# A change to a kernel

A Trainium2 kernel in raw Bass. Each change is traced through the code before it is run; then its result is given, and at the end why.

## The inputs

From the reference program:

~~~python
kernel_name = 'mk_adj_preln_d1_adj_r2_024428'
_drawn_inputs = setup_inputs
def setup_inputs(seed: int=0):
    np.random.seed(seed)
    _w = jnp.asarray
    def _rec_inputs():
        import jax
        import jax.numpy as jnp
        _gk = jax.random.key(seed)
        x = -0.0002928 + 1 * jax.random.normal(jax.random.fold_in(_gk, 1), (8, 1024, 256), jnp.float32)
        _a = jax.random.bernoulli(jax.random.fold_in(_gk, 2), 0.015625, (8, 1024, 1024))
        _a = jnp.logical_or(_a, jnp.swapaxes(_a, -1, -2))
        _a = jnp.logical_or(_a, jnp.eye(1024, dtype=bool))
        adj = _a.astype(jnp.int32)
        return (x, adj)
    x, adj = _rec_inputs()
    def _L0_gnn_setup():
        import jax, jax.numpy as jnp
        import numpy as np
        L = 3
        D = 256
        B, N = (8, 512)
        EPS = 1e-05
        def layernorm(x, gamma, beta):
            mu = jnp.mean(x, axis=-1, keepdims=True)
            var = jnp.var(x, axis=-1, keepdims=True)
            return (x - mu) * jax.lax.rsqrt(var + EPS) * gamma + beta
        key = jax.random.key(seed)
        ks = jax.random.split(key, 12)
        s = 1.0 / np.sqrt(D)
        node_features = jax.random.normal(ks[0], (B, N, D), dtype=jnp.float32)
        adjacency_matrix = jax.random.randint(ks[1], (B, N, N), 0, 2, dtype=jnp.int32)
        return {'node_features': node_features, 'adjacency_matrix': adjacency_matrix, 'attn_w': jax.random.normal(ks[2], (L, 2 * D), dtype=jnp.float32) * (1.0 / np.sqrt(2 * D)), 'attn_b': jax.random.normal(ks[3], (L,), dtype=jnp.float32) * 0.01, 'W1': jax.random.normal(ks[4], (L, D, 4 * D), dtype=jnp.float32) * s, 'b1': jnp.zeros((L, 4 * D), dtype=jnp.float32), 'W2': jax.random.normal(ks[5], (L, 4 * D, D), dtype=jnp.float32) * (1.0 / np.sqrt(4 * D)), 'b2': jnp.zeros((L, D), dtype=jnp.float32), 'g1': jnp.ones((L, D), dtype=jnp.float32), 'beta1': jnp.zeros((L, D), dtype=jnp.float32), 'g2': jnp.ones((L, D), dtype=jnp.float32), 'beta2': jnp.zeros((L, D), dtype=jnp.float32)}
    _L0_gnn_all = _L0_gnn_setup()
    _L0_gnn_in = {k: v for k, v in _L0_gnn_all.items() if k in ('attn_w', 'attn_b', 'W1', 'b1', 'W2', 'b2', 'g1', 'beta1', 'g2', 'beta2')}
    del _L0_gnn_all
    return {'x': x, 'adj': adj, 'L0_gnn_attn_w': _L0_gnn_in['attn_w'], 'L0_gnn_attn_b': _L0_gnn_in['attn_b'], 'L0_gnn_W1': _L0_gnn_in['W1'], 'L0_gnn_b1': _L0_gnn_in['b1'], 'L0_gnn_W2': _L0_gnn_in['W2'], 'L0_gnn_b2': _L0_gnn_in['b2'], 'L0_gnn_g1': _L0_gnn_in['g1'], 'L0_gnn_beta1': _L0_gnn_in['beta1'], 'L0_gnn_g2': _L0_gnn_in['g2'], 'L0_gnn_beta2': _L0_gnn_in['beta2']}
def setup_inputs(seed=0):
    import zlib
    import numpy as np
    out = dict(_drawn_inputs(seed))
    spreads = {'L0_gnn_b1': (0.0, 0.1),
     'L0_gnn_b2': (0.0, 0.1),
     'L0_gnn_g1': (1.0, 0.2),
     'L0_gnn_beta1': (0.0, 0.1),
     'L0_gnn_g2': (1.0, 0.2),
     'L0_gnn_beta2': (0.0, 0.1)}
    factors = {'L0_gnn_attn_b': 192.224}
    for name, (base, spread) in spreads.items():
        noise = np.random.default_rng([zlib.crc32(name.encode()), seed]).standard_normal(out[name].shape)
        drawn = base * np.exp(spread * noise) if base else spread * noise
        out[name] = jnp.asarray(drawn.astype(out[name].dtype))
    for name, factor in factors.items():
        out[name] = (out[name] * factor).astype(out[name].dtype)
    return out
~~~

## The kernel

This version passes the check below. Parts that the changes do not touch are left out, as marked.

~~~python
import concourse.bass as bass
from concourse import mybir
from contextlib import ExitStack
def gnn_kernel(nc, x, adj, attn_w, attn_b, W1, b1, W2, b2, g1, beta1, g2, beta2, out):
    f32, f16, bf16 = mybir.dt.float32, mybir.dt.float16, mybir.dt.bfloat16
    i32, u8 = mybir.dt.int32, mybir.dt.uint8
    ALU, ACT, AX = mybir.AluOpType, mybir.ActivationFunctionType, mybir.AxisListType
    RMAX = bass.bass_isa.ReduceOp.max
    B, N, D = x.shape
    L, F = b1.shape
    P = 128
    NT, DT, FT = N // P, D // P, F // P
    NC, CT = 2, NT // 2
    CN = CT * P
    PAIRS = B // 2
    EPS, SLOPE = 1e-5, 0.2
    OUTSIDE = -3.0e38
    PSCALE = 128.0
    WN = DT * F
    x_v = x.rearrange("b (t p) d -> b p t d", p=P)
    out_v = out.rearrange("b (t p) d -> b p t d", p=P)
    adj_v = adj.rearrange("b (t p) n -> b t p n", p=P)
    W1_v = W1.rearrange("l (c p) f -> l p c f", p=P)
    W2_v = W2.rearrange("l (c p) d -> l p c d", p=P)
    halves_dram = nc.dram_tensor("weight_halves", [L, P, 4 * WN], f16, kind="Internal").ap()
    ctx = ExitStack()
    with ctx:
        def sb(name, shape, dt):
            return ctx.enter_context(nc.sbuf_tensor(name, shape, dt))
        def sem(name):
            return ctx.enter_context(nc.semaphore(name))
        X = [sb(f"X{s}", [P, NT, D], f32) for s in range(2)]
        XH = [sb(f"XH{s}", [P, NT, D + 1], f16) for s in range(2)]
        XL = [sb(f"XL{s}", [P, NT, D], f16) for s in range(2)]
        BIAS = [sb(f"BIAS{s}", [P, NT, N], bf16) for s in range(2)]
        MASK = [sb(f"MASK{s}", [P, NT, N], u8) for s in range(2)]
        PH = sb("PH", [P, NT, N], f16)
        PL = sb("PL", [P, NT, N], f16)
        HTH = sb("HTH", [P, DT, CN], f16)
        HTL = sb("HTL", [P, DT, CN], f16)
        GR = 4
        GH = sb("GH", [P, GR, CN], f16)
        GL = sb("GL", [P, GR, CN], f16)
        WS = sb("WS", [P, 4, WN], f16)
        ER = 5
        E = sb("E", [P, ER, N], f32)
        US = sb("US", [P, N], f32)
        ADJ = sb("ADJ", [P, 2, N], i32)
        XO = sb("XO", [P, CT, D], f32)
        ROWS = sb("ROWS", [P, 6, L * D], f32)
        G1, BB, G2, BE2, WI, WJ = range(6)
        B1 = sb("B1", [P, L * FT], f32)
        GB1 = sb("GB1", [P, 2, L * DT], f32)
        AB = sb("AB", [P, L], f32)
        AB2 = sb("AB2", [P, 1], f32)
        XN = ADJ[:, :, :].bitcast(f32).rearrange("p a n -> p (a n)").rearrange("p (t d) -> p t d", d=D)
        IDF = sb("IDF", [P, P], f32)
        IDB = sb("IDB", [P, P], bf16)
        KP = 3 * 2 * NT
        SEL = sb("SEL", [KP, 2 * NT, P], bf16)
        NHALF = sb("NHALF", [P, CT], f32)
        JUNKN = sb("JUNKN", [P, N], bf16)
        JUNK = [JUNKN[:, 2 * D * i:2 * D * (i + 1)].bitcast(f32) for i in range(2)]
        DIAG = sb("DIAG", [P, P], f32)
        SI = [sb(f"SI{s}", [P, NT], f32) for s in range(2)]
        SJ = [sb(f"SJ{s}", [P, NT], f32) for s in range(2)]
        SJS = [sb(f"SJS{s}", [P, NT], f32) for s in range(2)]
        MX = sb("MX", [P, NT], f32)
        T1 = sb("T1", [P, NT], f32)
        T2 = sb("T2", [P, NT], f32)
        UV = sb("UV", [P, 2, NT], f32)
        REST = sb("REST", [P, 2, NT], f32)
        PARTW = sb("PARTW", [P, P], bf16)
        PARTS = PARTW[:, 0:KP].rearrange("p (a b c) -> p a b c", a=3, b=2)
        PT = sb("PT", [KP, P], bf16)
        RC = sb("RC", [P, NT], f32)
        BN = sb("BN", [P, NT, 6], f32)
        MV = sb("MV", [P, NT, 2], f32)
        MVB = sb("MVB", [P, NT, 2], f32)
        VE = sb("VE", [P, CT], f32)
        EPSC = sb("EPSC", [P, CT], f32)
        RS = sb("RS", [P, NT], f32)
        RSB = sb("RSB", [P, NT], f32)
        NMR = sb("NMR", [P, NT], f32)
        NMB = sb("NMB", [P, NT], f32)
        MAXES = sb("MAXES", [P, 7], f32)
        MAXED = sb("MAXED", [P, 7], f32)
        BOUND = sb("BOUND", [P, 5], f32)
        K = 10 + DT
        AW1, AW2, AH, AG, AXN, AXE, D1, D2, AB_, ABN, GS = range(11)
        LC = sb("LC", [P, L * K], f32)
        VC = sb("VC", [P, K], f32)
        SC = sb("SC", [P, K], f32)
        SB1 = sb("SB1", [P, FT], f32)
        VW = sb("VW", [P, 2, D], f32)
        AX0 = sb("AX0", [P, 1], f32)
        INV = sb("INV", [P, 5], f32)
        R = ctx.enter_context(nc.psum_tensor("R", [P, 4 * 512], f32))
        FB = [ctx.enter_context(nc.psum_tensor(f"FB{i}", [P, 512], f32)) for i in range(2)]
        AC = [ctx.enter_context(nc.psum_tensor(f"AC{i}", [P, 512], f32)) for i in range(2)]
        RU, RV = R[:, 0:N], R[:, N:2 * N]
        RT = R[:, N:N + P // 2].bitcast(bf16)
        RM = [R[:, N + 512 * i:N + 512 * i + 512].bitcast(bf16) for i in range(2)]
        const_in, const_ready = sem("const_in"), sem("const_ready")
        raw_in, maxes_ready, maxed, halves_ready, halves_out = (
            sem(n) for n in ("raw_in", "maxes_ready", "maxed", "halves_ready", "halves_out"))
        w1_in, w2_in = sem("w1_in"), sem("w2_in")
        x_in = [sem(f"x_in{s}") for s in range(2)]
        adj_in = [sem(f"adj_in{i}") for i in range(2)]
        adj_used, bias_ready, mask_turned, mask_ready = (
            sem(n) for n in ("adj_used", "bias_ready", "mask_turned", "mask_ready"))
        batch_var, batch_rstd, batch_norm = sem("batch_var"), sem("batch_rstd"), sem("batch_norm")
        batch_relu, xn_in, beta_done = sem("batch_relu"), sem("xn_in"), sem("beta_done")
        batch_scored, sp_steps = sem("batch_scored"), sem("sp_steps")
        xo_in, xo_sum, out_done = sem("xo_in"), sem("xo_sum"), sem("out_done")
        acc_full, acc_free = sem("acc_full"), sem("acc_free")
        f_full, f_free = sem("f_full"), sem("f_free")
        var_ready, rstd_ready = sem("var_ready"), sem("rstd_ready")
        nmr_ready, n_ready, r_ready, scored = (
            sem(k) for k in ("nmr_ready", "n_ready", "r_ready", "scored"))
        ht_hi = sem("ht_hi")
        g_hi, ff2_done = sem("g_hi"), sem("ff2_done")
        x_final, x_hi, x_lo = sem("x_final"), sem("x_hi"), sem("x_lo")
        parts_ready, parts_turned, turned_ready, rows_ready = (
            sem(n) for n in ("parts_ready", "parts_turned", "turned_ready", "rows_ready"))
        exps, e_max, u_copied = sem("exps"), sem("e_max"), sem("u_copied")
        p_f, p_hi, p_lo = sem("p_f"), sem("p_hi"), sem("p_lo")
        v_chain, a_chain, g_chain = sem("v_chain"), sem("a_chain"), sem("g_chain")
        ACC_N, FB_N = NT - 2 + 2 * NC, 2 + NC * (DT + FT)
        FULL_N, FF1_N = NT + NC, NC * (DT + FT)
        CONSTS = 11
        def h_use(c, d):
            return 2 + (DT + FT) * c + d
        def f_use(c, f):
            return 2 + (DT + FT) * c + DT + f
        WIDE = f_use(0, 4)
        def f_bank(i):
            return FB[i % 2] if i < WIDE or i % 4 < 2 else R[:, 512 * (i % 2):512 * (i % 2) + 512]
        def f_before(i):
            return (i - 2 if i < WIDE + 2 else i - 4) + 1 + 2
        VWB = E[:, 4, 0:L * D]
        FF_N = NC * FT
        def need(eng, s, v):
            if not (isinstance(v, int) and v <= 0):
                eng.wait_ge(s, v)
        def row(k, l):
            return ROWS[:, k, bass.ds(l * D, D)]
        def steps(eng, body):
            with eng.Fori(0, PAIRS) as p:
                with eng.Fori(0, L - 1) as l:
                    body(p, l, L * p + l, False)
                body(p, L - 1, L * p + (L - 1), True)
        block = ctx.enter_context(nc.Block())
        @block.sync
        def _(sp):
            for k, t in ((G1, g1), (BB, beta1), (G2, g2), (BE2, beta2)):
                sp.dma_start(ROWS[:, k, :], t.rearrange("l d -> (l d)").partition_broadcast(P)).then_inc(const_in, 16)
            sp.dma_start(VWB[:, :], b2.rearrange("l d -> (l d)").partition_broadcast(P)).then_inc(const_in, 16)
            for k, c in ((WI, 0), (WJ, D)):
                sp.dma_start(ROWS[:, k, :].rearrange("p (l d) -> p l d", l=L),
                             attn_w[:, c:c + D].partition_broadcast(P)).then_inc(const_in, 16)
            with nc.allow_non_contiguous_dma(reason="a few kilobytes of biases, once"):
                sp.dma_start(B1[:, :].rearrange("p (l f) -> p l f", l=L),
                             b1.rearrange("l (f p) -> p l f", p=P)).then_inc(const_in, 16)
                for k, t in ((0, g1), (1, beta1)):
                    sp.dma_start(GB1[:, k, :].rearrange("p (l c) -> p l c", l=L),
                                 t.rearrange("l (c p) -> p l c", p=P)).then_inc(const_in, 16)
            sp.dma_start(AB[:, :], attn_b.partition_broadcast(P)).then_inc(const_in, 16)
            def load_adj(v, b, free=0):
                for r in range(NT):
                    if r >= free:
                        need(sp, adj_used, NT * v + r - 1)
                    sp.dma_start(ADJ[:, r % 2, :], adj_v[b, r]).then_inc(adj_in[r % 2], 16)
            for l in range(L):
                need(sp, halves_ready, l)
                sp.dma_start(E[:, 0:2, :], W1_v[l]).then_inc(raw_in, 16)
                sp.dma_start(E[:, 2:4, :].rearrange("p a (c d) -> p (a c) d", d=D), W2_v[l]).then_inc(raw_in, 16)
                if l == 0:
                    for s in range(2):
                        sp.dma_start(X[s][:, :, :], x_v[s]).then_inc(x_in[s], 16)
                if l >= 1:
                    sp.wait_ge(halves_ready, l)
                    sp.dma_start(halves_dram[l - 1], (PH if l % 2 else PL)[:, :, :]).then_inc(halves_out, 16)
            sp.wait_ge(halves_ready, L)
            sp.dma_start(halves_dram[L - 1], (PH if L % 2 else PL)[:, :, :]).then_inc(halves_out, 16)
            sp.wait_ge(halves_out, 16 * L)
            for s in range(2):
                load_adj(s, s)
            def body(p, l, it, last):
                need(sp, f_free, 2 * FB_N * it + 2)
                sp.dma_start(WS[:, 0:2, :], halves_dram[bass.ds(l, 1), :, 0:2 * WN]).then_inc(w1_in, 16)
                need(sp, ff2_done, 2 * FF_N * it + GR)
                sp.dma_start(WS[:, 2:4, :], halves_dram[bass.ds(l, 1), :, 2 * WN:4 * WN]).then_inc(w2_in, 16)
                if last:
                    nxt = (p + 1) % PAIRS
                    for s in range(2):
                        def load_xo(c):
                            sp.wait_ge(out_done, 16 * (2 * (2 * p + s) + c) + 16)
                            sp.dma_start(XO[:, :, :], x_v[bass.ds(2 * p + s, 1), :,
                                                          CT * c:CT * c + CT, :]).then_inc(xo_in, 16)
                        def store_xo(c):
                            sp.wait_ge(xo_sum, 2 * (2 * p + s) + c + 1)
                            sp.dma_start(out_v[bass.ds(2 * p + s, 1), :, CT * c:CT * c + CT, :],
                                         XO[:, :, :]).then_inc(out_done, 16)
                        load_xo(0)
                        sp.wait_ge(batch_scored, 2 * p + s + 2)
                        sp.sem_inc(sp_steps, 1)
                        sp.wait_ge(x_final, 2 * it + 1 + 2 * s)
                        load_adj(2 * p + s + 2, bass.ds(2 * nxt + s, 1), free=2)
                        sp.wait_ge(adj_used, NT * (2 * p + s + 3))
                        sp.dma_start(XN, x_v[bass.ds(2 * nxt + s, 1)]).then_inc(xn_in, 16)
                        store_xo(0)
                        load_xo(1)
                        store_xo(1)
# ... lines 215 to 218 left out
        def _(pool):
            n = [0]
            def link(ins):
                n[0] += 1
                ins.then_inc(g_chain, 1)
                pool.wait_ge(g_chain, n[0])
# ... lines 225 to 237 left out
            for l in range(L):
                pool.wait_ge(maxes_ready, l + 1)
                pool.partition_all_reduce(MAXED[:, :], MAXES[:, :], P, RMAX).then_inc(maxed, 1)
            def rstd(mv, rs, c, ready, n_ready, done):
                pool.wait_ge(ready, n_ready)
                link(pool.tensor_tensor(VE[:, :], mv[:, CT * c:CT * c + CT, 1], EPSC[:, :], ALU.add))
                pool.tensor_tensor(rs[:, CT * c:CT * c + CT], VE[:, :], NHALF[:, :], ALU.pow).then_inc(done, 1)
                pool.wait_ge(done, n_ready)
            def spread_row(k, l):
                return row(k, l).unsqueeze(1).to_broadcast([P, CT, D])
            def batch(v):
                need(pool, batch_relu, NC * v)
                for c in range(NC):
                    rstd(MVB, RSB, c, batch_var, NC * v + c + 1, batch_rstd)
# ... lines 252 to 254 left out
            def p_lower(k, j):
                pool.wait_ge(p_hi, NT * k + j + 1)
                pool.tensor_tensor(PL[:, j, :], E[:, j % ER, :], PH[:, j, :], ALU.subtract).then_inc(p_lo, 1)
            for j in range(NT):
                p_lower(0, j)
            def body(p, l, it, last):
                pool.sem_clear(g_chain)
                n[0] = 0
                for s in range(2):
                    U = 2 * it + s
                    def affine(c, ready, n_ready, g, b, done):
                        xs = X[s][:, CT * c:CT * c + CT, :]
                        pool.wait_ge(ready, n_ready)
                        pool.sem_inc(g_chain, 1)
                        n[0] += 1
                        link(pool.tensor_tensor(xs, xs, spread_row(g, l), ALU.mult))
                        ins = pool.tensor_tensor(xs, xs, spread_row(b, l), ALU.add)
                        if done is None:
                            link(ins)
                        else:
                            ins.then_inc(done, 1)
                    def finished(c):
                        affine(c, scored, 2 * U + c + 1, G2, BE2, x_final if c == NC - 1 and not last else None)
                        if last:
                            done = 2 * (2 * p + s) + c
                            pool.wait_ge(xo_in, 16 * done + 16)
                            pool.tensor_tensor(XO[:, :, :], XO[:, :, :], X[s][:, CT * c:CT * c + CT, :],
                                               ALU.add).then_inc(xo_sum, 1)
                    rstd(MV, RS, 0, var_ready, 4 * U + 1, rstd_ready)
                    rstd(MV, RS, 1, var_ready, 4 * U + 2, rstd_ready)
                    affine(0, f_full, FF1_N * U + DT, G1, BB, r_ready)
                    for j in range(0, 4):
                        p_lower(U + 1, j)
                    rstd(MV, RS, 0, var_ready, 4 * U + 3, rstd_ready)
                    affine(1, f_full, FF1_N * U + (DT + FT) + DT, G1, BB, r_ready)
                    if last:
                        finished(0)
                    for j in range(4, 8):
                        p_lower(U + 1, j)
                    rstd(MV, RS, 1, var_ready, 4 * U + 4, rstd_ready)
                    if last:
                        batch(2 * p + s + 2)
                    else:
                        finished(0)
                        finished(1)
            steps(pool, body)
        @block.scalar
        def _(act):
            n = [0]
            def link(ins):
                n[0] += 1
                ins.then_inc(a_chain, 1)
                act.wait_ge(a_chain, n[0])
            PCOL = AB2[:, 0:1]
            def x_upper(s, k, ax):
                act.wait_ge(x_final, k + 1)
                act.activation(XH[s][:, :, D:D + 1], ax.unsqueeze(1).to_broadcast([P, NT, 1]), ACT.Copy)
                act.activation(XH[s][:, :, 0:D], X[s][:, :, :], ACT.Copy, scale=ax).then_inc(x_hi, 1)
            def batch_rows(v, rows):
                for c in range(NC):
                    act.wait_ge(batch_norm, NC * v + c + 1)
                    for t in range(CT * c, CT * c + CT):
                        ins = act.activation(rows[:, t, :], rows[:, t, :], ACT.Relu,
                                             bias=NMB[:, t:t + 1], scale=RSB[:, t:t + 1])
                    ins.then_inc(batch_relu, 1)
            def batch_mask(s, v, js):
                for j in js:
                    act.wait_ge(mask_turned, NT * v + j + 1)
                    act.activation(MASK[s][:, j, :], RM[j % 2], ACT.Relu, bias=PCOL).then_inc(mask_ready, 1)
            def copy_u(k):
                act.wait_ge(rows_ready, 2 * k + 2)
                need(act, e_max, NT * k)
                act.activation(US[:, :], RU, ACT.Copy).then_inc(u_copied, 1)
            def exp_tile(s, k, j):
                act.wait_ge(e_max, NT * k + j + 1)
                act.activation(E[:, j % ER, :], E[:, j % ER, :], ACT.Exp, bias=SJ[s][:, j:j + 1]).then_inc(exps, 1)
            def p_upper(k, j):
                act.wait_ge(p_f, NT * k + j + 1)
                act.activation(PH[:, j, :], E[:, j % ER, :], ACT.Copy).then_inc(p_hi, 1)
            act.wait_ge(const_in, 16 * CONSTS)
            act.wait_ge(const_ready, 5)
            for v in range(2):
                batch_rows(v, X[v])
                act.wait_ge(batch_relu, NC * v + NC)
                act.sem_inc(x_final, 1)
            act.wait_ge(batch_relu, NC * 2)
            x_upper(0, 0, AX0[:, :])
            for v in range(2):
                batch_mask(v, v, range(NT))
            copy_u(0)
            for js in (range(0, 4), range(4, 8)):
                for j in js:
                    exp_tile(0, 0, j)
                for j in js:
                    p_upper(0, j)
            def body(p, l, it, last):
                act.sem_clear(a_chain)
                n[0] = 0
                act.wait_ge(ff2_done, 2 * FF_N * it + GR)
                act.activation(SB1[:, :], B1[:, bass.ds(l * FT, FT)], ACT.Copy)
                link(act.activation(SC[:, :], LC[:, bass.ds(l * K, K)], ACT.Copy))
                for s in range(2):
                    U, o = 2 * it + s, 1 - s
                    def normed(c):
                        act.wait_ge(nmr_ready, 2 * U + c + 1)
                        for t in range(CT * c, CT * c + CT):
                            ins = act.activation(X[s][:, t, :], X[s][:, t, :], ACT.Identity,
                                                 bias=NMR[:, t:t + 1], scale=RS[:, t:t + 1])
                        ins.then_inc(n_ready, 1)
                    def ht_upper(c, d):
                        act.wait_ge(f_full, FF1_N * U + (DT + FT) * c + d + 1)
                        act.activation(HTH[:, d, :], f_bank(h_use(c, d))[:, :], ACT.Copy,
                                       scale=SC[:, GS + d:GS + d + 1]).then_inc(ht_hi, 1)
                    def gelu(c, f):
                        k = FT * c + f
                        act.wait_ge(f_full, FF1_N * U + (DT + FT) * c + DT + f + 1)
                        fb = f_bank(f_use(c, f))
                        link(act.activation(fb[:, :], fb[:, :], ACT.Gelu,
                                            bias=SB1[:, f:f + 1], scale=SC[:, D1:D1 + 1]))
                        act.wait_ge(ff2_done, FF_N * U + k + 1)
                        act.activation(GH[:, k % GR, :], fb[:, :], ACT.Copy,
                                       scale=SC[:, AG:AG + 1]).then_inc(g_hi, 1)
                    normed(0)
                    ht_upper(0, 0)
# ... lines 379 to 409 left out
                    if last:
                        batch_rows(2 * p + s + 2, XN)
                        act.wait_ge(xo_sum, 2 * (2 * p + s) + 2)
                        act.wait_ge(batch_relu, NC * (2 * p + s + 3))
                        act.activation(X[s][:, :, :], XN, ACT.Copy).then_inc(x_final, 1)
            steps(act, body)
        @block.tensor
        def _(pe):
            def turn_parts(k, half, masks):
                pe.wait_ge(parts_ready, 2 * k + half + 1)
                if half == 0:
                    need(pe, e_max, NT * k)
                    if not (isinstance(k, int) and k == 0):
                        pe.wait_ge(f_free, FB_N * (k - 1) + 2)
                    need(pe, mask_ready, masks)
                pe.transpose(RT, PARTW[:, :], IDB[:, :]).then_inc(parts_turned, 1)
            def spread(k, half):
                pe.wait_ge(turned_ready, 2 * k + half + 1)
                for q in range(2 * NT if half else NT):
                    ins = pe.matmul(R[:, q * P:(q + 1) * P], SEL[:, q, :], PT[:, :], start=True, stop=True)
                ins.then_inc(rows_ready, 1)
            def batch_mask(s, v, k, j):
                if j == 0:
                    pe.wait_ge(bias_ready, NT * v + NT)
                    need(pe, e_max, NT * k)
                need(pe, mask_ready, NT * v + j - 1)
                for r in range(NT):
                    ins = pe.transpose(RM[j % 2][:, r * P:(r + 1) * P], BIAS[s][:, r, j * P:(j + 1) * P], IDB[:, :])
                ins.then_inc(mask_turned, 1)
            pe.wait_ge(const_ready, 5)
            pe.wait_ge(const_in, 16 * CONSTS)
            for l in range(L):
                pe.wait_ge(raw_in, 32 * (l + 1))
                for f in range(FT):
                    for d in range(DT):
                        ins = pe.matmul(FB[0][:, f:f + 1], E[:, d, f * P:(f + 1) * P],
                                        GB1[:, 1, DT * l + d:DT * l + d + 1], start=(d == 0), stop=(d == DT - 1))
                ins.then_inc(beta_done, 1)
            for v in range(2):
                for j in range(NT):
                    batch_mask(v, v, 0, j)
            for half in range(2):
                turn_parts(0, half, NT * 2)
                spread(0, half)
            def body(p, l, it, last):
                for s in range(2):
                    U = 2 * it + s
                    def attend(t):
# ... lines 458 to 462 left out
                        if t < 2:
                            pe.wait_ge(f_free, FB_N * U + t + 1)
                        else:
                            pe.wait_ge(acc_free, ACC_N * U + t - 1)
                        ac = (FB if t < 2 else AC)[t % 2]
                        for j in range(NT):
                            ph, pl = PH[:, j, t * P:(t + 1) * P], PL[:, j, t * P:(t + 1) * P]
# ... lines 470 to 475 left out
                    def turn_h(c, d):
                        if d == 0:
                            pe.wait_ge(n_ready, 2 * U + c + 1)
                        i = h_use(c, d)
                        pe.wait_ge(f_free, FB_N * U + f_before(i))
                        for t in range(CT):
                            ins = pe.transpose(f_bank(i)[:, t * P:(t + 1) * P],
                                               X[s][:, CT * c + t, d * P:(d + 1) * P], IDF[:, :])
                        ins.then_inc(f_full, 1)
                    def first(c, f):
# ... lines 486 to 492 left out
                        else:
                            pe.wait_ge(f_free, FB_N * U + max(f_before(i), f_use(c, 0) + 2))
                        for d in range(DT):
                            cols = slice(d * F + f * P, d * F + (f + 1) * P)
# ... lines 497 to 560 left out
        def _(dve):
            n = [0]
            def mark(ins):
                n[0] += 1
                ins.then_inc(v_chain, 1)
                return n[0]
            def after(m):
                dve.wait_ge(v_chain, m)
            def link(ins):
                after(mark(ins))
            def split_parts():
                link(dve.tensor_copy(PARTS[:, 0], UV[:, :, :]))
                link(dve.tensor_tensor(REST[:, :, :], UV[:, :, :], PARTS[:, 0], ALU.subtract))
                link(dve.tensor_copy(PARTS[:, 1], REST[:, :, :]))
                link(dve.tensor_tensor(REST[:, :, :], REST[:, :, :], PARTS[:, 1], ALU.subtract))
                dve.tensor_copy(PARTS[:, 2], REST[:, :, :]).then_inc(parts_ready, 1)
            def node_parts(s, k):
                need(dve, parts_turned, 2 * k)
                link(dve.tensor_copy(UV[:, 0, :], SJ[s][:, :]))
                split_parts()
            def turned(k, half):
                dve.wait_ge(parts_turned, 2 * k + half + 1)
                dve.tensor_copy(PT[:, :], RT[0:KP, :]).then_inc(turned_ready, 1)
            def row_max(s, k, t):
                link(dve.tensor_tensor_reduce(JUNKN[:, :], RU, BIAS[s][:, t, :], 1.0, OUTSIDE, ALU.add, ALU.max,
                                              MX[:, t:t + 1]))
            def row_parts(s, k, ab):
                link(dve.tensor_scalar(T1[:, :], SI[s][:, :], ab, None, ALU.add))
                link(dve.tensor_tensor(T2[:, :], T1[:, :], MX[:, :], ALU.add))
                link(dve.scalar_tensor_tensor(T2[:, :], T2[:, :], SLOPE, T2[:, :], ALU.mult, ALU.max))
                dve.tensor_tensor(UV[:, 0, :], T1[:, :], T2[:, :], ALU.subtract)
                link(dve.scalar_tensor_tensor(UV[:, 1, :], T1[:, :], SLOPE, T2[:, :], ALU.mult, ALU.subtract))
                split_parts()
            def larger(s, k, j):
                if j == 0:
                    dve.wait_ge(u_copied, k + 1)
                if j == 0 or j >= ER:
                    dve.wait_ge(p_lo, NT * k + ER + max(j - ER + 1, 0))
                dve.scalar_tensor_tensor(E[:, j % ER, :], RV, SJS[s][:, j:j + 1], US[:, :], ALU.add,
                                         ALU.max).then_inc(e_max, 1)
            def masked(s, k, j):
                dve.wait_ge(exps, NT * k + j + 1)
                dve.scalar_tensor_tensor(E[:, j % ER, :], E[:, j % ER, :], 1.0, MASK[s][:, j, :], ALU.min,
                                         ALU.mult).then_inc(p_f, 1)
            def scores(s, t, rows, used):
                for k, to in ((0, SI), (1, SJ)):
                    if used[k]:
                        after(used[k])
                    used[k] = mark(dve.tensor_tensor_reduce(JUNK[k], rows[:, t, :], VW[:, k, :], 1.0, 0.0, ALU.mult,
                                                            ALU.add, to[s][:, t:t + 1]))
            def scores_end(s, c, done=None):
                after(n[0])
                cs = slice(CT * c, CT * c + CT)
                ins = dve.tensor_scalar(SJS[s][:, cs], SJ[s][:, cs], SLOPE - 1.0, None, ALU.mult)
                if done is None:
                    link(ins)
                else:
                    ins.then_inc(done, 1)
            def node_scores(s, c, rows, done=None):
                used = [n[0], n[0]]
                for t in range(CT * c, CT * c + CT):
                    scores(s, t, rows, used)
                scores_end(s, c, done)
            def x_lower(s, k, ax):
                dve.wait_ge(x_hi, k + 1)
                dve.scalar_tensor_tensor(XL[s][:, :, :], X[s][:, :, :], ax, XH[s][:, :, 0:D],
                                         ALU.mult, ALU.subtract).then_inc(x_lo, 1)
            def batch_bias(s, v, r):
                dve.wait_ge(adj_in[r % 2], 16 * (NT // 2) * v + 16 * (r // 2 + 1))
                link(dve.tensor_scalar(BIAS[s][:, r, :], ADJ[:, r % 2, :], 0.0, OUTSIDE, ALU.is_le, ALU.mult))
                blk = slice(r * P, (r + 1) * P)
                dve.tensor_tensor(DIAG[:, :], ADJ[:, r % 2, blk], IDF[:, :], ALU.add).then_inc(adj_used, 1)
                dve.wait_ge(adj_used, NT * v + r + 1)
                dve.tensor_scalar(BIAS[s][:, r, blk], DIAG[:, :], 0.0, OUTSIDE, ALU.is_le,
                                  ALU.mult).then_inc(bias_ready, 1)
            def batch_stats(v, rows):
                for c in range(NC):
                    ts = range(CT * c, CT * c + CT)
                    for t in ts:
                        m = mark(dve.bn_stats(BN[:, t, :], rows[:, t, :]))
                    after(m)
                    for t in ts:
                        ins = dve.bn_aggr(MVB[:, t, :], BN[:, t, :])
                    ins.then_inc(batch_var, 1)
            def batch_shift(v):
                need(dve, batch_relu, NC * v)
                for c in range(NC):
                    cs = slice(CT * c, CT * c + CT)
                    dve.wait_ge(batch_rstd, NC * v + c + 1)
                    dve.scalar_tensor_tensor(NMB[:, cs], MVB[:, cs, 0], -1.0, RSB[:, cs], ALU.mult,
                                             ALU.mult).then_inc(batch_norm, 1)
            def batch_scores(s, v, rows):
                for c in range(NC):
                    dve.wait_ge(batch_relu, NC * v + c + 1)
                    node_scores(s, c, rows, batch_scored if c == NC - 1 else None)
            dve.memset(AB2[:, :], PSCALE).then_inc(v_chain, 1)
            n[0] += 1
            dve.sem_inc(acc_free, 2)
            dve.sem_inc(f_free, 2)
            dve.sem_inc(ff2_done, GR)
            dve.sem_inc(p_lo, ER)
            link(dve.memset(UV[:, :, :], 0.0))
            link(dve.memset(PARTW[:, :], 0.0))
            link(dve.memset(AX0[:, :], 2.0 ** 9))
            dve.wait_ge(const_in, 16 * CONSTS)
            dve.wait_ge(const_ready, 5)
            for l in range(L):
                dve.wait_ge(raw_in, 32 * (l + 1))
                if l:
                    dve.wait_ge(maxed, l)
                w1, w2 = (E[:, 2 * a:2 * a + 2, :].rearrange("p a n -> p (a n)") for a in range(2))
                def at(k, l=l):
                    return LC[:, K * l + k:K * l + k + 1]
                def biggest(k, src):
                    return dve.tensor_reduce(MAXES[:, k:k + 1], src, AX.X, ALU.max, apply_absolute_value=True)
                biggest(0, w1)
                biggest(1, w2)
                biggest(2, row(G1, l))
                biggest(3, row(BB, l))
                biggest(4, B1[:, FT * l:FT * l + FT])
                biggest(5, row(G2, l))
                biggest(6, row(BE2, l)).then_inc(maxes_ready, 1)
                dve.wait_ge(maxed, l + 1)
                root = float(D) ** 0.5
                link(dve.tensor_copy(BOUND[:, 0:2], MAXED[:, 0:2]))
                link(dve.scalar_tensor_tensor(BOUND[:, AH:AH + 1], MAXED[:, 2:3], root, MAXED[:, 3:4],
                                              ALU.mult, ALU.add))
                link(dve.scalar_tensor_tensor(BOUND[:, AXN:AXN + 1], MAXED[:, 5:6], root, MAXED[:, 6:7],
                                              ALU.mult, ALU.add))
                link(dve.scalar_tensor_tensor(BOUND[:, AG:AG + 1], BOUND[:, AH:AH + 1], float(D), MAXED[:, 0:1],
                                              ALU.mult, ALU.mult))
                link(dve.tensor_tensor(BOUND[:, AG:AG + 1], BOUND[:, AG:AG + 1], MAXED[:, 4:5], ALU.add))
                link(dve.tensor_scalar(BOUND[:, :], BOUND[:, :], 1e-12, None, ALU.max))
                link(dve.tensor_scalar(BOUND[:, AXN:AXN + 1], BOUND[:, AXN:AXN + 1], 0.25, None, ALU.max))
                link(dve.tensor_scalar(BOUND[:, :].bitcast(i32), BOUND[:, :].bitcast(i32), 0x7F800000, None,
                                       ALU.bitwise_and))
                link(dve.reciprocal(INV[:, :], BOUND[:, :]))
                sc = LC[:, K * l:K * l + 5]
                link(dve.tensor_scalar(sc, INV[:, :], 2.0 ** 13, None, ALU.mult))
                if l == L - 1:
                    link(dve.tensor_copy(at(AXN), AX0[:, :]))
                link(dve.tensor_copy(at(AXE), at(AXN, l - 1) if l else AX0[:, :]))
                link(dve.tensor_tensor(at(D1), at(AW1), at(AH), ALU.mult))
                link(dve.tensor_tensor(at(D2), at(AW2), at(AG), ALU.mult))
                link(dve.reciprocal(at(D1), at(D1)))
                link(dve.reciprocal(at(D2), at(D2)))
                link(dve.tensor_scalar(LC[:, K * l + GS:K * l + GS + DT], GB1[:, 0, DT * l:DT * l + DT], at(AH),
                                       None, ALU.mult))
                dve.wait_ge(beta_done, l + 1)
                b1l = B1[:, FT * l:FT * l + FT]
                link(dve.tensor_tensor(b1l, b1l, FB[0][:, 0:FT], ALU.add))
                ST = PL if l % 2 else PH
                if l >= 2:
                    dve.wait_ge(halves_out, 16 * (l - 1))
                for a, w in enumerate((w1, w2)):
                    hi, lo = (ST[:, 4 * a + 2 * h:4 * a + 2 * h + 2, :].rearrange("p a n -> p (a n)")
                              for h in range(2))
                    link(dve.tensor_scalar(hi, w, sc[:, a:a + 1], None, ALU.mult))
                    link(dve.scalar_tensor_tensor(lo, w, sc[:, a:a + 1], hi, ALU.mult, ALU.subtract))
                dve.sem_inc(halves_ready, 1)
            link(dve.tensor_tensor(ROWS[:, BB, :], ROWS[:, BB, :], VWB, ALU.add))
            for l in range(1, L):
                for k in (WI, WJ):
                    link(dve.tensor_tensor_reduce(JUNK[0], row(k, l), row(BE2, l - 1), 1.0, 0.0, ALU.mult, ALU.add,
                                                  RC[:, 0:1]))
                    link(dve.tensor_tensor(AB[:, l:l + 1], AB[:, l:l + 1], RC[:, 0:1], ALU.add))
                    link(dve.tensor_tensor(row(k, l), row(k, l), row(G2, l - 1), ALU.mult))
            for l in range(L):
                link(dve.tensor_copy(LC[:, K * l + AB_:K * l + AB_ + 1], AB[:, l:l + 1]))
                link(dve.tensor_copy(LC[:, K * l + ABN:K * l + ABN + 1], AB[:, (l + 1) % L:(l + 1) % L + 1]))
            link(dve.tensor_copy(VW[:, :, :], ROWS[:, WI:WJ + 1, 0:D]))
            for v in range(2):
# ... lines 733 to 737 left out
            for v in range(2):
                for r in range(NT):
                    batch_bias(v, v, r)
            x_lower(0, 0, AX0[:, :])
            node_parts(0, 0)
            turned(0, 0)
            dve.wait_ge(rows_ready, 1)
            for t in range(NT):
                row_max(0, 0, t)
            row_parts(0, 0, AB[:, 0:1])
            turned(0, 1)
            dve.wait_ge(mask_ready, NT * 2)
            dve.wait_ge(halves_out, 16 * L)
            for js in (range(0, 4), range(4, 8)):
                for j in js:
                    larger(0, 0, j)
                for j in js:
                    masked(0, 0, j)
            def body(p, l, it, last):
                dve.sem_clear(v_chain)
                n[0] = 0
                dve.wait_ge(f_free, 2 * FB_N * it + 2)
                dve.tensor_copy(VC[:, :], LC[:, bass.ds(l * K, K)])
                link(dve.tensor_copy(VW[:, :, :], ROWS[:, WI:WJ + 1, bass.ds(0 if last else (l + 1) * D, D)]))
                for s in range(2):
                    U, o = 2 * it + s, 1 - s
                    k = U + 1
                    ab = VC[:, AB_:AB_ + 1] if s == 0 else VC[:, ABN:ABN + 1]
                    def stats(t, attend=False):
                        if attend:
                            if t < 2:
                                dve.wait_ge(f_free, FB_N * U + t + 3)
                            else:
                                dve.wait_ge(acc_free, ACC_N * U + t + 1)
                        return mark(dve.bn_stats(BN[:, t, :], X[s][:, t, :]))
                    def aggregate(t, m):
                        after(m)
                        ins = dve.bn_aggr(MV[:, t, :], BN[:, t, :])
                        if t % CT == CT - 1:
                            ins.then_inc(var_ready, 1)
                    def attended(t):
                        ac = (FB if t < 2 else AC)[t % 2]
                        dve.wait_ge(acc_full, FULL_N * U + t + 1)
                        m = mark(dve.reciprocal(RC[:, t:t + 1], ac[:, D:D + 1]))
                        b = stats(t - 1, True) if t % CT else None
                        after(m)
                        dve.scalar_tensor_tensor(X[s][:, t, :], ac[:, 0:D], RC[:, t:t + 1], X[s][:, t, :],
                                                 ALU.mult, ALU.add).then_inc(f_free if t < 2 else acc_free, 1)
                        if b:
                            aggregate(t - 1, b)
                        if t % CT == CT - 1:
                            aggregate(t, stats(t, True))
                    def shift(c):
                        cs = slice(CT * c, CT * c + CT)
                        dve.wait_ge(rstd_ready, 4 * U + c + 1)
                        dve.scalar_tensor_tensor(NMR[:, cs], MV[:, cs, 0], -1.0, RS[:, cs], ALU.mult,
                                                 ALU.mult).then_inc(nmr_ready, 1)
                    def ht_lower(c, d):
                        dve.wait_ge(ht_hi, 4 * U + 2 * c + d + 1)
                        dve.scalar_tensor_tensor(HTL[:, d, :], f_bank(h_use(c, d))[:, :], VC[:, GS + d:GS + d + 1],
                                                 HTH[:, d, :], ALU.mult, ALU.subtract).then_inc(f_free, 1)
                    def gelu_lower(c, f):
                        g = FT * c + f
                        dve.wait_ge(g_hi, FF_N * U + g + 1)
                        dve.scalar_tensor_tensor(GL[:, g % GR, :], f_bank(f_use(c, f))[:, :], VC[:, AG:AG + 1],
                                                 GH[:, g % GR, :], ALU.mult, ALU.subtract).then_inc(f_free, 1)
                    def fed(c):
                        dve.wait_ge(r_ready, 2 * U + c + 1)
                        for q in range(CT):
                            t = CT * c + q
                            if q == 0:
                                dve.wait_ge(acc_full, FULL_N * U + NT + c + 1)
                            if q == 2:
                                dve.wait_ge(ff2_done, FF_N * U + FT * (c + 1) + GR)
                            ins = dve.scalar_tensor_tensor(X[s][:, t, :], AC[q // 2][:, (q % 2) * D:(q % 2 + 1) * D],
                                                           VC[:, D2:D2 + 1], X[s][:, t, :], ALU.mult, ALU.add)
                            if q % 2:
                                ins.then_inc(acc_free, 1)
                    def fed_stats(c):
                        dve.wait_ge(acc_free, ACC_N * U + NT + 2 * c + 2)
                        ms = [stats(CT * c + q) for q in range(CT)]
                        for q in range(CT):
                            aggregate(CT * c + q, ms[q])
                    def tail_rows(c):
                        dve.wait_ge(rstd_ready, 4 * U + 3 + c)
                        for t in range(CT * c, CT * c + CT):
                            ins = dve.tensor_scalar(X[s][:, t, :], X[s][:, t, :], MV[:, t, 0:1], RS[:, t:t + 1],
                                                    ALU.subtract, ALU.mult)
                            if t < CT * c + CT - 1 or not last:
                                at = mark(ins)
                            else:
                                ins.then_inc(scored, 1)
                        return [0 if last else at, 0 if last else at]
                    def tail_scores(t, used):
                        if not last:
                            scores(s, t, X[s], used)
                            if t % CT == CT - 1:
                                scores_end(s, t // CT, scored)
                    def new_bias(r):
                        if last:
                            batch_bias(s, 2 * p + s + 2, r)
# ... lines 839 to 865 left out
                    gelu_lower(0, 3)
                    dve.wait_ge(mask_ready, NT * (2 * p + 2) + (NT if last and s else 0))
                    shift(1)
                    larger(o, k, 0)
# ... lines 870 to 920 left out
                    if last:
# ... lines 922 to 926 left out
                        dve.wait_ge(xo_in, 16 * (2 * (2 * p + s) + 2))
                        dve.tensor_tensor(XO[:, :, :], XO[:, :, :], xs, ALU.add).then_inc(xo_sum, 1)
                        batch_scores(s, 2 * p + s + 2, XN)
                    else:
# ... lines 931 to 933 left out
_INS = ['x', 'adj', 'L0_gnn_attn_w', 'L0_gnn_attn_b', 'L0_gnn_W1', 'L0_gnn_b1', 'L0_gnn_W2', 'L0_gnn_b2',
        'L0_gnn_g1', 'L0_gnn_beta1', 'L0_gnn_g2', 'L0_gnn_beta2']
_OUTS = [((8, 1024, 256), 'float32')]
def kernel(**inputs):
# ... lines 938 to 943 left out
    for name in _INS:
        a = _np.ascontiguousarray(inputs[name])
        arrays[f"in_{name}_dram"] = a
        args.append(nc.dram_tensor(f"in_{name}_dram", a.shape, _mybir.dt.from_np(a.dtype), kind="ExternalInput").ap())
    for i, (shape, dtype) in enumerate(_OUTS):
        dt = _mybir.dt.from_np(_np.dtype(dtype))
        args.append(nc.dram_tensor(f"out_{i}_dram", shape, dt, kind="ExternalOutput").ap())
# ... lines 951 to 955 left out
~~~

## The check

Each version is built for the chip and then run in the instruction-level simulator with its race detector on. The run must end, and the outputs must be finite and agree with the reference within bounds. A version can fail by a data race, a semaphore race, a deadlock, NaN or inf, wrong values, a read of memory that it has not written, or a refusal by the build. The simulator fills memory that was never written with NaN and refuses most reads of bytes that still belong to an earlier tile. The race detector takes semaphore waits and drains, with what follows from them, as order. Queue order serves between TensorE's matmuls and transposes, except in the row-tile case below; on another engine it does not order a compute instruction's write after an earlier compute instruction's read, whatever the distance. It also counts as data races, when nothing orders them, two engines on one PSUM bank and 32-partition quadrant, reads included; two matmuls from different row tiles of one tiling mode into one bank and quadrant; and two Pool instructions in which different Q7 cores both read or both write the same 16 partitions, the cores being counted from each operand's start partition. A wait on an engine's compute instruction covers its earlier compute instructions. Most reads of SBUF or PSUM bytes last written under another tensor's name are refused, padding included.

## Change 1, to the kernel above

~~~diff
--- before.py
+++ after.py
@@ -53,6 +53,8 @@
         GB1 = sb("GB1", [P, 2, L * DT], f32)
         AB = sb("AB", [P, L], f32)
         AB2 = sb("AB2", [P, 1], f32)
+        RAW = [E[:, 0:4, :].rearrange("p a n -> p (a n)"),
+               BIAS[0][:, :, :].rearrange("p a n -> p (a n)").bitcast(f32)]
         XN = ADJ[:, :, :].bitcast(f32).rearrange("p a n -> p (a n)").rearrange("p (t d) -> p t d", d=D)
         IDF = sb("IDF", [P, P], f32)
         IDB = sb("IDB", [P, P], bf16)
@@ -102,8 +104,9 @@
         RT = R[:, N:N + P // 2].bitcast(bf16)
         RM = [R[:, N + 512 * i:N + 512 * i + 512].bitcast(bf16) for i in range(2)]
         const_in, const_ready = sem("const_in"), sem("const_ready")
-        raw_in, maxes_ready, maxed, halves_ready, halves_out = (
-            sem(n) for n in ("raw_in", "maxes_ready", "maxed", "halves_ready", "halves_out"))
+        raw_in = [sem(f"raw_in{i}") for i in range(2)]
+        maxes_ready, maxed, halves_ready, halves_out = (
+            sem(n) for n in ("maxes_ready", "maxed", "halves_ready", "halves_out"))
         w1_in, w2_in = sem("w1_in"), sem("w2_in")
         x_in = [sem(f"x_in{s}") for s in range(2)]
         adj_in = [sem(f"adj_in{i}") for i in range(2)]
@@ -111,6 +114,7 @@
             sem(n) for n in ("adj_used", "bias_ready", "mask_turned", "mask_ready"))
         batch_var, batch_rstd, batch_norm = sem("batch_var"), sem("batch_rstd"), sem("batch_norm")
         batch_relu, xn_in, beta_done = sem("batch_relu"), sem("xn_in"), sem("beta_done")
+        scales_ready, w_hi = sem("scales_ready"), sem("w_hi")
         batch_scored, sp_steps = sem("batch_scored"), sem("sp_steps")
         xo_in, xo_sum, out_done = sem("xo_in"), sem("xo_sum"), sem("out_done")
         acc_full, acc_free = sem("acc_full"), sem("acc_free")
@@ -140,6 +144,8 @@
             return (i - 2 if i < WIDE + 2 else i - 4) + 1 + 2
         VWB = E[:, 4, 0:L * D]
         FF_N = NC * FT
+        def half_place(l, a, h):
+            return (PL if l % 2 else PH)[:, 4 * a + 2 * h:4 * a + 2 * h + 2, :].rearrange("p a n -> p (a n)")
         def need(eng, s, v):
             if not (isinstance(v, int) and v <= 0):
                 eng.wait_ge(s, v)
@@ -166,26 +172,30 @@
                     sp.dma_start(GB1[:, k, :].rearrange("p (l c) -> p l c", l=L),
                                  t.rearrange("l (c p) -> p l c", p=P)).then_inc(const_in, 16)
             sp.dma_start(AB[:, :], attn_b.partition_broadcast(P)).then_inc(const_in, 16)
-            def load_adj(v, b, free=0):
-                for r in range(NT):
+            def load_adj(v, b, free=0, tiles=range(NT)):
+                for r in tiles:
                     if r >= free:
                         need(sp, adj_used, NT * v + r - 1)
                     sp.dma_start(ADJ[:, r % 2, :], adj_v[b, r]).then_inc(adj_in[r % 2], 16)
+            def store_halves(l):
+                sp.wait_ge(halves_ready, l + 1)
+                sp.dma_start(halves_dram[l], (PL if l % 2 else PH)[:, :, :]).then_inc(halves_out, 16)
             for l in range(L):
-                need(sp, halves_ready, l)
-                sp.dma_start(E[:, 0:2, :], W1_v[l]).then_inc(raw_in, 16)
-                sp.dma_start(E[:, 2:4, :].rearrange("p a (c d) -> p (a c) d", d=D), W2_v[l]).then_inc(raw_in, 16)
-                if l == 0:
+                need(sp, halves_ready, l - 1)
+                for a, (w, k) in enumerate(((W1_v, DT), (W2_v, FT))):
+                    sp.dma_start(RAW[l % 2][:, a * WN:(a + 1) * WN].rearrange("p (c f) -> p c f", c=k),
+                                 w[l]).then_inc(raw_in[l % 2], 16)
+                if l == 1:
                     for s in range(2):
                         sp.dma_start(X[s][:, :, :], x_v[s]).then_inc(x_in[s], 16)
-                if l >= 1:
-                    sp.wait_ge(halves_ready, l)
-                    sp.dma_start(halves_dram[l - 1], (PH if l % 2 else PL)[:, :, :]).then_inc(halves_out, 16)
-            sp.wait_ge(halves_ready, L)
-            sp.dma_start(halves_dram[L - 1], (PH if L % 2 else PL)[:, :, :]).then_inc(halves_out, 16)
+                    load_adj(0, 0, tiles=range(0, 2))
+                if l >= 2:
+                    store_halves(l - 2)
+            for l in range(max(L - 2, 0), L):
+                store_halves(l)
+            load_adj(0, 0, tiles=range(2, NT))
+            load_adj(1, 1)
             sp.wait_ge(halves_out, 16 * L)
-            for s in range(2):
-                load_adj(s, s)
             def body(p, l, it, last):
                 need(sp, f_free, 2 * FB_N * it + 2)
                 sp.dma_start(WS[:, 0:2, :], halves_dram[bass.ds(l, 1), :, 0:2 * WN]).then_inc(w1_in, 16)
@@ -333,6 +343,13 @@
                 act.activation(PH[:, j, :], E[:, j % ER, :], ACT.Copy).then_inc(p_hi, 1)
             act.wait_ge(const_in, 16 * CONSTS)
             act.wait_ge(const_ready, 5)
+            for l in range(L):
+                act.wait_ge(scales_ready, l + 1)
+                if l >= 2:
+                    act.wait_ge(halves_out, 16 * (l - 1))
+                for a in range(2):
+                    act.activation(half_place(l, a, 0), RAW[l % 2][:, a * WN:(a + 1) * WN], ACT.Copy,
+                                   scale=LC[:, K * l + a:K * l + a + 1]).then_inc(w_hi, 1)
             for v in range(2):
                 batch_rows(v, X[v])
                 act.wait_ge(batch_relu, NC * v + NC)
@@ -439,10 +456,10 @@
             pe.wait_ge(const_ready, 5)
             pe.wait_ge(const_in, 16 * CONSTS)
             for l in range(L):
-                pe.wait_ge(raw_in, 32 * (l + 1))
+                pe.wait_ge(raw_in[l % 2], 32 * (l // 2 + 1))
                 for f in range(FT):
                     for d in range(DT):
-                        ins = pe.matmul(FB[0][:, f:f + 1], E[:, d, f * P:(f + 1) * P],
+                        ins = pe.matmul(FB[l % 2][:, f:f + 1], RAW[l % 2][:, d * F + f * P:d * F + (f + 1) * P],
                                         GB1[:, 1, DT * l + d:DT * l + d + 1], start=(d == 0), stop=(d == DT - 1))
                 ins.then_inc(beta_done, 1)
             for v in range(2):
@@ -665,10 +682,10 @@
             dve.wait_ge(const_in, 16 * CONSTS)
             dve.wait_ge(const_ready, 5)
             for l in range(L):
-                dve.wait_ge(raw_in, 32 * (l + 1))
+                dve.wait_ge(raw_in[l % 2], 32 * (l // 2 + 1))
                 if l:
                     dve.wait_ge(maxed, l)
-                w1, w2 = (E[:, 2 * a:2 * a + 2, :].rearrange("p a n -> p (a n)") for a in range(2))
+                w1, w2 = (RAW[l % 2][:, a * WN:(a + 1) * WN] for a in range(2))
                 def at(k, l=l):
                     return LC[:, K * l + k:K * l + k + 1]
                 def biggest(k, src):
@@ -708,15 +725,12 @@
                                        None, ALU.mult))
                 dve.wait_ge(beta_done, l + 1)
                 b1l = B1[:, FT * l:FT * l + FT]
-                link(dve.tensor_tensor(b1l, b1l, FB[0][:, 0:FT], ALU.add))
-                ST = PL if l % 2 else PH
-                if l >= 2:
-                    dve.wait_ge(halves_out, 16 * (l - 1))
+                link(dve.tensor_tensor(b1l, b1l, FB[l % 2][:, 0:FT], ALU.add))
+                dve.sem_inc(scales_ready, 1)
                 for a, w in enumerate((w1, w2)):
-                    hi, lo = (ST[:, 4 * a + 2 * h:4 * a + 2 * h + 2, :].rearrange("p a n -> p (a n)")
-                              for h in range(2))
-                    link(dve.tensor_scalar(hi, w, sc[:, a:a + 1], None, ALU.mult))
-                    link(dve.scalar_tensor_tensor(lo, w, sc[:, a:a + 1], hi, ALU.mult, ALU.subtract))
+                    dve.wait_ge(w_hi, 2 * l + a + 1)
+                    link(dve.scalar_tensor_tensor(half_place(l, a, 1), w, sc[:, a:a + 1], half_place(l, a, 0),
+                                                  ALU.mult, ALU.subtract))
                 dve.sem_inc(halves_ready, 1)
             link(dve.tensor_tensor(ROWS[:, BB, :], ROWS[:, BB, :], VWB, ALU.add))
             for l in range(1, L):
~~~

### Trace

**Step 1. The diff, in order.**
- `RAW`: two fp32 views, `E[:, 0:4, :]` and all of `BIAS[0]`, each meant to hold W1 and W2 of one layer.
- `raw_in` becomes two semaphores, and `scales_ready` and `w_hi` are new.
- `half_place(l, a, h)` names the PH/PL slices that hold the halves.
- SP: `load_adj` gains `tiles`, `store_halves` is new, and weight loads alternate over `RAW[l % 2]`. X and the first two ADJ tiles move to `l == 1`, and stores lag by two.
- Activation: a new loop writes the upper halves and increments `w_hi`.
- PE: beta matmuls read `RAW[l % 2]` and write `FB[l % 2]`.
- DVE: waits `raw_in[l % 2]`, reads `FB[l % 2]`, increments `scales_ready`, waits `w_hi`, writes only lower halves. Its own `halves_out` wait is gone from the layer loop.

**Step 2. Do the views fit?** With P=128, NT=8, N=1024, D=256, F=1024: DT=2, FT=8, WN=2·1024=2048. One `RAW` entry needs 2·2048·4 = 16384 bytes per partition. `E[:, 0:4, :]` is 4·1024·4 = 16384, and `BIAS[0]` is 8·1024·2 = 16384. The W1 part splits as c=2, f=1024 and the W2 part as c=8, 256 columns, which match `W1_v[l]` and `W2_v[l]`. The PE index `d * F + f * P` ends at 1024+1024=2048, inside the W1 part. No SBUF tensor is added. The view keeps the name of its tensor, so writes and reads of these bytes share a name.

**Step 3. Can a load overwrite a `RAW` slot still being read?** SP has `need(sp, halves_ready, l - 1)`. For l=0 and l=1 the value is at most 0, and the slots are fresh. For l=2 it is 1, and slot 0 is reused.

DVE raises `halves_ready` to 1 after these: `wait_ge(beta_done, 1)`, which covers PE's matmuls on slot 0; `wait_ge(w_hi, 1)` and `wait_ge(w_hi, 2)`, which cover Activation's two reads; and its own linked reads. The unlinked `biggest` reads are covered by `maxes_ready`, through Pool, back by `maxed`. All readers of slot 0 have finished when the load goes out.

**Step 4. The `raw_in` counts.** Slot 0 receives two DMAs at l=0 (32) and two at l=2 (64); slot 1 receives two at l=1 (32). Waits are `32 * (l // 2 + 1)`: 32, 32, 64. Could l=2 increments satisfy the l=0 wait? The l=2 loads follow `halves_ready` 1, which follows both DVE's wait and PE's wait for 32, the latter through `beta_done`. Each wait needs every increment then issued, so the warning in the Trainium skill's DMA page about flights sharing a semaphore is met. Activation never waits on `raw_in`, but `scales_ready` follows DVE's wait on it.

**Step 5. PSUM banks.** At l=0 PE writes FB[0]. At l=1 it writes FB[1], possibly while DVE still reads `FB[0][:, 0:FT]`. Each FB tensor is 512 fp32, one 2 KiB bank, so those are two banks. The Trainium skill's PSUM page makes different banks safe for concurrent engines. At l=2 PE returns to FB[0]; its `raw_in[0]` wait for 64 lies behind `halves_ready` 1, hence behind DVE's linked read of FB[0].

DVE's read at l=1 of FB[1] needs `beta_done` 2. Could FB[1] be reused later before DVE read it? PE's next work waits for `bias_ready` 8, which DVE raises after all three layers. Within a bank each column runs d=0 with start, then d=1, before the next column's start, so clearing bits harms no open sum.

**Step 6. Upper and lower halves.** Order for one layer: DVE links `sc` and the b1 add, then `sem_inc(scales_ready, 1)`. Activation waits l+1 and reads `LC[:, K*l + a]`, which are AW1 and AW2, written by the linked `sc` instruction. It writes planes 4a..4a+1. DVE waits `2*l + a + 1`: 1, 2 / 3, 4 / 5, 6, then reads the upper half and writes planes 4a+2..4a+3. While Activation writes planes 4:6 for a=1, DVE may write 2:4; these are disjoint. A Copy with a per-partition scale pointer is legal on that engine, and the product by a power of two rounds to fp16 as the old multiplication did.

**Step 7. Reuse of PH at l=2.** Activation has `wait_ge(halves_out, 16 * (l - 1))`, so 16. Store 0 is issued in SP's l=2 trip after `halves_ready` 1. DVE's removed wait survives transitively: its write to PH's lower planes follows `w_hi` 5, which follows Activation's wait.

But can store 1's partial increments fill the 16? Store 1 goes out at `halves_ready` 2, with no wait on store 0. On silicon the DMA page says a shared count can pass early. The before version has the same overlap: store 0 at l=1, store 1 at l=2 after `halves_ready` 2, DVE waiting 16. The issuing queue and the increments are unchanged, so the change adds no new ordering gap; a residual doubt stays open here. PL at l=1 is its first use.

**Step 8. Is there a cycle?** l=0: loads, PE beta 1, DVE `scales_ready` 1, Activation `w_hi` 2, DVE `halves_ready` 1. l=1 needs nothing from stores. SP's l=2 then passes, issues the loads and store 0. Layer 2: Activation waits `scales_ready` 3 and `halves_out` 16, both coming. `store_halves(1)` and `(2)` wait 2 and 3, which DVE reaches. Pool's `maxed` loop needs only DVE.

SP then loads ADJ r=2 after `adj_used` 1, up to r=7 after 6, and v=1 r=0 after 7. DVE's printed `batch_bias` needs only those tiles. SP's `halves_out` wait of 48 now comes after, and DVE's own wait of 48 comes after its bias work. Everything drains. Lines 733 to 737 are left out.

**Step 9. Early ADJ and X loads.** Tiles 0 and 1 go into slots 0 and 1 once, with `need` values -1 and 0; tile 2 resumes with 1. `adj_in` totals per slot stay 64 per batch. X goes to its own tensors with `x_in` at 16 each. The Pool setup lines 225 to 237 are left out; no printed line touches ADJ, X or BIAS[0] before these loads.

**Step 10. BIAS[0] afterwards.** The first `batch_bias(0, 0, 0)` write follows DVE's l=1 waits: `raw_in[1]` 32 for the DMA, `beta_done` 2 for PE, `w_hi` 4 for Activation, and its own link. Each `BIAS[0]` row is then written over all 1024 columns before PE transposes it or `row_max` reads it. E is likewise written by `larger` only after `w_hi` 6 and `beta_done` 3.

**Step 11. Weighing.** No fault follows from the printed lines. The riskiest new access is the use of `BIAS[0]` as fp32 weight staging; `dve.wait_ge(w_hi, 2 * l + a + 1)` together with `dve.wait_ge(beta_done, l + 1)` closes it. Next is the PH reuse of step 7, held by Activation's `halves_out` wait. The forecast is a pass.

Verdict before the run: it passes the check (chance of passing: 86 in 100).

### Result

The version failed with a semaphore race.

~~~text
SemaphoreRace: Activation (I-968) waits for semaphore $107 halves_out >= 16, which can be met by SP (I-75) (incremented it to 16) and also by SP (I-77) (incremented it to 32): on hardware the wait may pass after either.
~~~

## Trying a fix

Step 7 raised this as its residual doubt, then dismissed it. Activation's layer-2 `halves_out` wait for 16 is I-968; SP's I-75 is store 0 and I-77 store 1. Store 1 must follow store 0's completion, so `store_halves` needs a wait; that also orders store 2.

~~~diff
--- before.py
+++ after.py
@@ -180,4 +180,5 @@
             def store_halves(l):
                 sp.wait_ge(halves_ready, l + 1)
+                need(sp, halves_out, 16 * l)
                 sp.dma_start(halves_dram[l], (PL if l % 2 else PH)[:, :, :]).then_inc(halves_out, 16)
             for l in range(L):
~~~

Store 1 is issued only after `halves_out` reaches 16, so its increments follow those that Activation's wait counts; store 2 likewise waits for 32. Waits for 48 count all three. No deadlock arises: each awaited store was issued earlier, and its completion depends on nothing later. No memory or semaphore is added. The remaining risk is a second fault hidden by this one, perhaps around the staging in `BIAS[0]` or the left-out lines. Chance of passing: 88 in 100.

The patched version passed the check.

The run confirms that the wait added in `store_halves` removes the race and hides no second fault that the check finds; it was not run on a chip. It cures the fault and gives up the overlap of consecutive stores, with later ADJ loads behind them. "Store 1 must follow store 0's completion" is too strong: holding store 1 until `w_hi` reaches 5, past Activation's wait, would do. Store 2's wait is not needed for this race.

## Why change 1 failed

For a wait for at least a count, an uncounted increment is safe after the wait or after the counted increments. In change 1 no printed wait gives either order. The Trainium skill's DMA page has engines finish separately, so on a chip store 1's early increments could let Activation overwrite PH under store 0 (not run).

The trace in hindsight. Step 7 asked the right question, "can store 1's partial increments fill the 16?", but set it aside because "the before version has the same overlap" and "the change adds no new ordering gap". The first is so only in that neither form makes SP wait for store 0 before it issues store 1. The second is false: it overlooks what the diff moves, and a similar overlap in a passing kernel is no order.

Before, SP issued store 0 in the l=1 trip, ahead of the l=2 weight loads, and DVE passed `raw_in` 96 before its `halves_out` wait. Now store 0 follows those loads, store 1 comes after it with only a `halves_ready` wait between, and the `halves_out` wait sits on Activation. In the old form both store 0 and the layer-2 loads have 128 partitions outermost and spread over the same 16 engines, and within each ring the later loads' writes come after store 0's reads. So `raw_in` at 96 already put store 0's reads of PH before DVE's writes there, whichever store's increments met the `halves_out` wait. That wait at 96 is likely why the check accepted the old form; no run tested it.

Step 11 also errs: it calls the PH reuse "held by Activation's `halves_out` wait", the very wait that step 7 had left open. The patched version makes that wait sound.

To carry over. When DMA stores that share one semaphore are moved or delayed, check for each partial-count wait that no earlier wait of its engine already covers (as `raw_in` at 96 likely did in the old form) that every increment it does not count is ordered after either that wait or all the increments it counts; a similar overlap in the passing code does not close the question.
